# A change to a kernel

A Trainium2 kernel in raw Bass. Each change is traced through the code before it is run; then its result is given, and at the end why.

## The inputs

From the reference program:

~~~python
kernel_name = 'mk_decoder_postln_d2_seqx_r4_80c7e3'
~~~

The reference program's inputs, by name, type and shape:

~~~text
x: float32 [8, 256, 256]
ctx_1024: float32 [8, 120, 256]
L0_attn_kernel: float32 [3, 16, 256, 64]
L0_attn_WO: float32 [1, 1024, 256]
L0_xattn_Wq: float32 [256, 256]
L0_xattn_bq: float32 [256]
L0_xattn_Wk: float32 [256, 256]
L0_xattn_bk: float32 [256]
L0_xattn_Wv: float32 [256, 256]
L0_xattn_bv: float32 [256]
L0_xattn_Wo: float32 [256, 256]
L0_xattn_bo: float32 [256]
L0_ffn_w_gate: float32 [1024, 256]
L0_ffn_w_up: float32 [1024, 256]
L0_ffn_w_down: float32 [256, 1024]
L1_attn_ln1_g: float32 [256]
L1_attn_ln1_b: float32 [256]
L1_attn_ln2_g: float32 [256]
L1_attn_ln2_b: float32 [256]
L1_attn_Wq: float32 [256, 256]
L1_attn_bq: float32 [256]
L1_attn_Wk: float32 [256, 256]
L1_attn_bk: float32 [256]
L1_attn_Wv: float32 [256, 256]
L1_attn_bv: float32 [256]
L1_attn_Wi: float32 [256, 1]
L1_attn_bi: float32 [1]
L1_attn_Wf: float32 [256, 1]
L1_attn_bf: float32 [1]
L1_attn_Wo: float32 [256, 256]
L1_attn_bo: float32 [256]
L1_attn_W1: float32 [256, 768]
L1_attn_b1: float32 [768]
L1_attn_W2: float32 [768, 256]
L1_attn_b2: float32 [256]
L1_xattn_Wq: float32 [256, 256]
L1_xattn_bq: float32 [256]
L1_xattn_Wk1: float32 [256, 256]
L1_xattn_bk1: float32 [256]
L1_xattn_Wk2: float32 [256, 256]
L1_xattn_bk2: float32 [256]
L1_xattn_Wv1: float32 [256, 256]
L1_xattn_bv1: float32 [256]
L1_xattn_Wv2: float32 [256, 256]
L1_xattn_bv2: float32 [256]
L1_xattn_Wo: float32 [256, 256]
L1_xattn_bo: float32 [256]
L1_xattn_g0: float32 [256]
L1_xattn_beta0: float32 [256]
L1_xattn_g1: float32 [256]
L1_xattn_beta1: float32 [256]
L1_ffn_cn_w1: float32 [256, 256]
L1_ffn_cn_b1: float32 [256]
L1_ffn_cn_w2: float32 [256, 128]
L1_ffn_cn_b2: float32 [128]
L1_ffn_cn_w3: float32 [128, 64]
L1_ffn_cn_b3: float32 [64]
L1_ffn_cn_w4: float32 [64, 1]
L1_ffn_cn_b4: float32 [1]
L1_ffn_gc_w1: float32 [256, 128]
L1_ffn_gc_b1: float32 [128]
L1_ffn_gc_w2: float32 [128, 64]
L1_ffn_gc_b2: float32 [64]
L1_ffn_gc_w3: float32 [64, 1]
L1_ffn_gc_b3: float32 [1]
L1_ffn_adaptive_range: float32 [1]
~~~

## The kernel

This version passes the check below. Parts that the changes do not touch are left out, as marked.

~~~python
from contextlib import ExitStack
import concourse.bass as bass
from concourse import mybir
ALU = mybir.AluOpType
ACT = mybir.ActivationFunctionType
AX = mybir.AxisListType
F32 = mybir.dt.float32
BF16 = mybir.dt.bfloat16
P = 128
EPS = 1e-5
MAGIC = 12582912.0
COL_NAMES = ["L0_xattn_bq", "L0_xattn_bk", "L1_attn_ln1_g", "L1_attn_ln1_b", "L1_attn_ln2_g",
# ... lines 13 to 16 left out
             "L1_xattn_g1", "L1_xattn_beta1"]
SCALAR_NAMES = ["L1_attn_bf", "L1_attn_bi", "L1_ffn_cn_b4", "L1_ffn_gc_b3", "L1_ffn_adaptive_range"]
class Signal:
    def __init__(self, sem, per, before=0, stride=1):
        self.sem, self.per, self.before, self.stride = sem, per, before, stride
    def at(self, it, k):
        return it * self.per + self.before + self.stride * (k - 1) + 1
def first_pass(it):
    return isinstance(it, int) and it == 0
def decoder(nc, I, out):
    x = I["x"]
    B, S, D = x.shape
    H, DH0 = I["attn_q"].shape[1:]
    DH = D // H
    KD = D // P
    NB = 2
    M = I["ctx_turned"].shape[3] // NB
    NI = B // NB
    T = NB * S // P
    TS = S // P
    N = NB * S
    J = H * DH0 // P
    HC = P // DH
    F0 = I["ffn_gate"].shape[1]
    F1 = I["L1_attn_W1"].shape[1]
    C0, C1 = F0 // P, F1 // P
# ... lines 43 to 49 stand in the diff
        def sb(name, shape, dt=F32):
            return es.enter_context(nc.sbuf_tensor(name, shape, dt))
        def signal(name, per=1):
            return Signal(es.enter_context(nc.semaphore(name)), per)
        def signals(name, steps, each=1):
            sem = es.enter_context(nc.semaphore(name))
            return {n: Signal(sem, each * len(steps), each * i) for i, n in enumerate(steps)}
        def signal_rounds(name, steps, rounds=1):
            sem = es.enter_context(nc.semaphore(name))
            return [Signal(sem, rounds * len(steps), i, len(steps)) for i in range(len(steps))]
        PS = es.enter_context(nc.psum_tensor("PS", [P, 8, 512], F32))
        def bank(n):
            return PS[:, n, :]
        def bank16(n):
            return PS[:, n, :].bitcast(BF16)
        SCORE_X = (2, 0)
        TOKEN_X = (3, 6)
        WEIGH_X = (6, 6, 6, 1)
        ATTEND = (4, 5, 3, 6)
        SCORE_1 = (3, 4, 5, 6)
        MLP_OUT = (2, 1)
        QUERY_1 = (2, 0)
        BACK, OUT_1 = (0, 3), (1, 4)
        HIDDEN, CROSSED = (2, 6), (1, 0)
        TURN_BANK = {"x1": (0, 1), "h": (0, 1), "m": (0, 1), "x4": (0, 1), "z0": (0, 0), "c0": (1, 0)}
        VALUE_FILL = (7, 6, 7, 7, 7, 7, 7, 7)
# ... lines 76 to 151 left out
        V, Q, K, E, R = 0, 4096, 8192, 12288, 16384
# ... lines 153 to 226 left out
        state = (view(work, E, P, [KD, N]), view(x2_room, 0, P, [KD, N]))
# ... lines 228 to 232 left out
        twist = view(x1_room, 0, P, [NB, KD, S])
# ... lines 234 to 274 left out
        k0_done, k0_kept = signal("k0_done", J), signal("k0_kept", J)
# ... lines 276 to 298 left out
            "h_steps", ("max", "clip", "inverse", "later scale", "scale", "rounding"), T)
        h_q = signal("h_q", T)
        hq_turned, hq_kept = signal("hq_turned", T), signal("hq_kept", T)
        y3_done = signal("y3_done", TS)
        vm_done, vm_kept = signal("vm_done", TS), signal("vm_kept", TS)
        om_done, om_biased, om_kept = signal("om_done", TS), signal("om_biased", TS), signal("om_kept", TS)
        fi_done = signal("fi_done", NB)
        fi_exp, fi_ln = signal_rounds("fi_act_steps", ("exp", "ln"))
        fi_z, fi_abs, fi_min, fi_log, lf_ready, bias_ready = signal_rounds(
            "fi_dve_steps", ("z", "abs z", "min(z, 0)", "log sigmoid", "log f in columns", "bias"))
        frow_done, fcol_done = signal("frow_done", NB), signal("fcol_done")
        expo_done, decay_done = signal("expo_done", NB), signal("decay_done", NB)
        am_done = signal("am_done", T)
        den_done, dinv_done, gated_done = signal("den_done", T), signal("dinv_done", T), signal("gated_done", T)
        xm_done = signal("xm_done", T)
        z1_done, z1_kept, lm_done, mt_done = (signal(n, C1) for n in ("z1_done", "z1_kept", "lm_done", "mt_done"))
        xr_part, xr_done = signal("xr_part"), signal("xr_done")
        y4_done = signal("y4_done", TS)
        GX = NB * KD
        q1_done, q1_kept = signal("q1_done", NB), signal("q1_kept", NB)
        s1_done, m1_done, p1_done = (signal(n, GX * HC) for n in ("s1_done", "m1_done", "p1_done"))
        i1_done, v1p_done, av1_done = (signal(n, 2 * GX) for n in ("i1_done", "v1p_done", "av1_done"))
        o1_kept = signal("o1_kept", GX)
        o1_turned = signal("o1_turned", TS)
        z0g_done = signal("z0g_done", NB)
        y5_done, y5_biased = signal("y5_done", TS), signal("y5_biased", TS)
        x4b_done, z1g_done = signal("x4b_done"), signal("z1g_done", NB)
        x5_signed = signal("x5_signed", NB)
        CB = CYCLES * NB
        def in_turn(r, b):
            return 1 + [step for group in STEPS for step in group].index((b, r))
        hh1_done, hh1_kept, hh2_done, hh2_kept, hh3_done, hh3_kept = (
            signal(n, k) for n, k in (("hh1_done", NB), ("hh1_kept", CB), ("hh2_done", CB), ("hh2_kept", CB), ("hh3_done", CB),
                                      ("hh3_kept", CB)))
        tf_done, tf_tanh, cpl_done, twist_done = (signal(n, CB) for n in ("tf_done", "tf_tanh", "cpl_done", "twist_done"))
        st_done = [signal("st_done_%d" % b, CYCLES) for b in range(NB)]
        crossed_done = signal("crossed_done", NB)
        z_part_done, z_plain_done = ([signal("%s_%d" % (n, b), CYCLES - 1) for b in range(NB)] for n in ("z_part", "z_plain"))
        w_part_done, z_crossed_done = signal("w_part_done", NB), signal("z_crossed_done", NB)
        final_turned = signal("final_turned", NB)
        gg1_done, gg2_done, gg3_done = signal_rounds("gg_pe_steps", ("layer 1", "layer 2", "layer 3"), NB)
        gg1_kept, gg2_kept, gg3_tanh = signal_rounds("gg_act_steps", ("gelu 1", "gelu 2", "tanh"), NB)
        base_done = signal("base_done", NB)
        N_CONST = 12
        N_ZEROED = 1
        N_SMALL = 8
        N_COLS = 3
        blk = es.enter_context(nc.Block())
        def by_tile(w, k):
            return w.rearrange("(k p) n -> p k n", k=k)
        def load_x(sp, it):
            if not first_pass(it):
                sp.wait_ge(normed["1"].sem, normed["1"].at(it - 1, NB))
            sp.dma_start(xa[:, :, :], x[it * NB:(it + 1) * NB].rearrange("b (t p) d -> p (b t) d", p=P)).then_inc(x_in.sem, 16)
        def load_x_turned(sp, it):
            if not first_pass(it):
                sp.wait_ge(k0_done.sem, k0_done.at(it - 1, J))
            sp.dma_start(turned_x[:, :, :], I["x_turned"][it]).then_inc(xt_in.sem, 16)
        def load_ctx_turned(sp, it):
            if not first_pass(it):
                sp.wait_ge(k1_done.sem, k1_done.at(it - 1, 2))
            sp.dma_start(ctxt[:, :, :], I["ctx_turned"][it]).then_inc(ctx_in_s.sem, 16)
        def store(sp, it):
            sp.wait_ge(normed["out"].sem, normed["out"].at(it, NB))
            sp.dma_start(out[it * NB:(it + 1) * NB].rearrange("b (t p) d -> p (b t) d", p=P), y[:, :, :]).then_inc(out_sent.sem, 16)
# ... lines 364 to 410 left out
        def _(pe):
# ... lines 412 to 439 left out
            def values0(it, n):
# ... lines 441 to 443 left out
                elif n > 1:
# ... lines 445 to 460 left out
            def keys0(it, j, halves=(0, 1)):
                if 0 in halves:
                    if j == 0:
                        pe.wait_ge(q0_kept.sem, q0_kept.at(it, J))
                    elif j == 3:
                        pe.wait_ge(p1_done.sem, p1_done.at(it - 1, GX * HC))
                    elif j == 7:
                        pe.wait_ge(gg3_tanh.sem, gg3_tanh.at(it - 1, NB))
                    else:
                        pe.wait_ge(k0_kept.sem, k0_kept.at(it, 3 if j == 4 else j))
                for k in halves:
                    mm = pe.matmul(bank(KEY_FILL[j]), wk0[:, k, j * P:(j + 1) * P], turned_x[:, k, :],
                                   start=(k == 0), stop=(k == KD - 1))
                if 1 in halves:
                    mm.then_inc(k0_done.sem, 1)
# ... lines 476 to 492 left out
                    if j < 2:
                        pe.wait_ge(v0_kept.sem, 2 * T - 1 + j)
                    else:
                        pe.wait_ge(q0_kept.sem, j - 1)
                    for k in range(KD):
                        mm = pe.matmul(bank(7 - j % 2), wq0[:, k, j * P:(j + 1) * P], turned_x[:, k, :],
                                       start=(k == 0), stop=(k == KD - 1))
                    mm.then_inc(q0_done.sem, 1)
                pe.wait_ge(got["k0"].sem, 16)
                first_keys0(0)
            def first_keys0(j):
                if j < 2:
                    pe.wait_ge(q0_kept.sem, J - 1 + j)
                else:
                    pe.wait_ge(k0_kept.sem, j - 1)
                for k in range(KD):
                    mm = pe.matmul(bank(7 - j % 2), wk0[:, k, j * P:(j + 1) * P], turned_x[:, k, :],
                                   start=(k == 0), stop=(k == KD - 1))
                mm.then_inc(k0_done.sem, 1)
            def warm():
                pe.wait_ge(ones_ready.sem, 1)
                for n in range(10):
                    pe.matmul(bank(0)[:, 0:P], ones[:, :], ones[:, :], start=True, stop=True)
            def scores0(it, u, last=None):
                j, b = u // NB, u % NB
                if u == 0:
                    pe.wait_ge(q0_kept.sem, q0_kept.at(it, J))
                elif u == 1:
                    if last is not None:
                        pe.wait_ge(tf_tanh.sem, tf_tanh.at(last, in_turn(CYCLES - 1, 0)))
                else:
                    pe.wait_ge(p0_done.sem, p0_done.at(it, 2 * (u - 1)))
                if b == 0:
                    pe.wait_ge(k0_kept.sem, k0_kept.at(it, j + 1))
                for st in range(TS):
                    for hh in range(2):
                        rows = slice(hh * DH0, (hh + 1) * DH0)
                        mm = pe.matmul(bank(2 * (u % 2) + hh)[:, st * S:(st + 1) * S],
                                       q0[rows, j, b * S + st * P:b * S + (st + 1) * P],
                                       k0[rows, j, b, :], start=True, stop=True)
                        if st == TS - 1:
                            mm.then_inc(s0_done.sem, 1)
            def turn0(it, u, last=None):
                pe.wait_ge(n0_done.sem, n0_done.at(it, u + 1))
                if u > 0:
                    pe.wait_ge(t0_kept_v.sem, t0_kept_v.at(it, u))
                    pe.wait_ge(t0_kept_a.sem, t0_kept_a.at(it, u))
                elif last is not None:
                    pe.wait_ge(k0_kept.sem, k0_kept.at(it, J))
                for n in range(2 * TS * TS):
                    hh, tt, st = n // 4, n // 2 % 2, n % 2
                    for half in range(2):
                        rows = slice(64 * half, 64 * (half + 1))
                        mm = pe.transpose(bank(4 + half)[:, n * 64:(n + 1) * 64],
                                          e0[u % 3][rows, st, hh, tt * P:(tt + 1) * P], ident[rows, rows])
                        if n == 2 * TS * TS - 1:
                            mm.then_inc(t0_done.sem, 1)
            def weigh0(it, u, last):
                j, b = u // NB, u % NB
                if u == 0 and last is not None:
                    pe.wait_ge(summed["out"].sem, summed["out"].at(last, NB))
                elif u == 0:
# ... lines 555 to 618 left out
            def scores_x(it, n):
# ... lines 620 to 622 left out
                elif n % 4 == 0:
# ... lines 624 to 641 left out
            def weigh_x(it, m, then=None):
# ... lines 643 to 648 left out
                elif m < NB * KD - 1:
# ... lines 650 to 786 left out
                for kv in range(2):
                    for r in range(HP):
                        mm = pe.matmul(bank(2)[32 * r:32 * r + 32, g % 2 * S:(g % 2 + 1) * S], v1p[:, par, r, kv, :, :], e1[:, par, r, kv, :],
                                       start=(par == 0 and kv == 0), stop=(par == 1 and kv == 1))
                mm.then_inc(av1_done.sem, 1)
            def turn_back(it, b):
                pe.wait_ge(o1_kept.sem, o1_kept.at(it, KD * (b + 1)))
                for ts in range(TS):
                    for c in range(KD):
                        mm = pe.transpose(bank(BACK[b])[:, ts * D + c * P:ts * D + (c + 1) * P],
                                          o1[:, c, b * S + ts * P:b * S + (ts + 1) * P], ident[:, :])
                mm.then_inc(o1_turned.sem, 1)
            def out_1(it, b, halves=(0, 1)):
                pe.wait_ge(kept["z0"].sem, kept["z0"].at(it, b + 1))
                for ts in halves:
                    mm = project_rows(it, turned_a, c_w["Wo"], KD, D, TS * b + ts, OUT_1[b])
                if 1 in halves:
                    mm.then_inc(y5_done.sem, 1)
            def net_1(it, b):
                pe.wait_ge(kept["c0"].sem, kept["c0"].at(it, b + 1))
                project_columns(n_w1, b, HIDDEN[b], turned_a).then_inc(hh1_done.sem, 1)
            def net_1_crossed(it, b, halves=(0, 1)):
                for c in halves:
                    for k, lhs in enumerate((n_w1[:, 0, c * P:(c + 1) * P], n_w1_negated[:, c * P:(c + 1) * P])):
                        mm = pe.matmul(bank(CROSSED[b])[:, c * S:(c + 1) * S], lhs, turned_a[:, KD - 1 - k, b * S:(b + 1) * S],
                                       start=(k == 0), stop=(k == KD - 1))
                if 1 in halves:
                    mm.then_inc(crossed_done.sem, 1)
            def net_2(it, r, b):
                pe.wait_ge(hh1_kept.sem, hh1_kept.at(it, in_turn(r, b)))
                for k in range(KD):
                    mm = pe.matmul(bank(3 + b)[:, 0:S], n_w2[:, k, :], h1[:, k, b * S:(b + 1) * S],
                                   start=(k == 0), stop=(k == KD - 1))
                mm.then_inc(hh2_done.sem, 1)
            def net_3(it, r, b):
                pe.wait_ge(hh2_kept.sem, hh2_kept.at(it, in_turn(r, b)))
                pe.matmul(bank(3 + b)[0:G3, S:2 * S], n_w3[:, :], h2[:, b * S:(b + 1) * S], start=True, stop=True
                          ).then_inc(hh3_done.sem, 1)
            def net_4(it, r, b):
                pe.wait_ge(hh3_kept.sem, hh3_kept.at(it, in_turn(r, b)))
                pe.matmul(bank(3 + b)[:, 0:S], n_w4_wide[:, :], h3[:, b * S:(b + 1) * S], start=True, stop=True
                          ).then_inc(tf_done.sem, 1)
            def global_net_1(it, b, then):
                pe.wait_ge(kept["c0"].sem, kept["c0"].at(it, b + 1))
                if then is not None:
                    pe.wait_ge(k0_kept.sem, k0_kept.at(then, 4))
                for k in range(KD):
                    mm = pe.matmul(bank(5)[:, b:b + 1], g_w1[:, k, :], gsum[:, k, b:b + 1], start=(k == 0), stop=(k == KD - 1))
                mm.then_inc(gg1_done.sem, 1)
            def global_net_2(it, b):
                pe.wait_ge(gg1_kept.sem, gg1_kept.at(it, b + 1))
                pe.matmul(bank(5)[0:G3, 2 + b:3 + b], g_w2[:, :], gh1[:, b:b + 1], start=True, stop=True).then_inc(gg2_done.sem, 1)
            def global_net_3(it, b):
# ... lines 840 to 877 stand in the diff
                turn_final(it, 0, then)
                net_3(it, 2, 1)
                net_4(it, 2, 1)
            def turn_final(it, b, then=None):
                n = (7, 6)[b]
                pe.wait_ge(st_done[b].sem, st_done[b].at(it, CYCLES))
                if b == 0 and then is not None:
                    pe.wait_ge(k0_kept.sem, k0_kept.at(then, J - 1))
                for ts in range(TS):
                    for c in range(KD):
                        mm = pe.transpose(bank(n)[:, ts * D + c * P:ts * D + (c + 1) * P],
                                          turned_a[:, c, b * S + ts * P:b * S + (ts + 1) * P], ident[:, :])
                mm.then_inc(final_turned.sem, 1)
            def attn0(it, last=None, then=None):
                if last is None:
                    scores0(it, 1)
                    for j in range(1, 6):
                        first_keys0(j)
                    scores0(it, 2)
                    scores0(it, 3)
                    turn0(it, 0)
                    first_keys0(6)
                    first_keys0(7)
                    scores0(it, 4)
                    turn0(it, 1)
                    context0_keys(it)
                    scores0(it, 5)
                else:
                    keys0(it, J - 1, (0,))
                    scores0(it, 1, last)
                    keys0(it, J - 1, (1,))
# ... lines 909 to 1043 left out
            def cross1(it, then=None):
# ... lines 1045 to 1049 left out
                    queries0(then, 6, (1,))
                for n in range(0, GX * HC, 2):
                    scores_1(it, n)
                    if n == 0:
                        turn_normed(it, "x4", xs["4"], 1)
                    if then is not None and n == 2:
                        queries0(then, 7)
                    if n == 4:
                        queries_1(it, 1, (0,))
                    if n == 8:
                        queries_1(it, 1, (1,))
                    if n == 20:
                        turn_back(it, 0)
                    if then is not None and n in (12, 16, 20, 24):
                        keys0(then, (n - 12) // 8, (1 - n // 4 % 2,))
                    if n == 24:
                        turn_normed(it, "z0", aff, 0)
                    if n in (28, 30):
                        out_1(it, 0, ((n - 28) // 2,))
                    if n % HP == 2 and n > HP:
                        weigh_1(it, n // HP - 1)
                weigh_1(it, 2 * GX - 1)
                turn_back(it, 1)
                if then is not None:
                    keys0(then, 2)
                turn_normed(it, "z0", aff, 1)
# ... lines 1076 to 1083 stand in the diff
                ffn0(it, then)
                if first_pass(it):
                    pe.wait_ge(got["attn1"].sem, 16 * (4 + 2 * KD))
                    pe.wait_ge(got["x1"].sem, 16 * 2)
                    pe.wait_ge(got["ffn1"].sem, 16 * 7)
                    pe.wait_ge(small_ready.sem, N_SMALL)
                attn1(it, then)
                cross1(it, then)
                coupled_ffn(it, then)
            warm()
            project_first()
            pe.wait_ge(zeroed.sem, N_ZEROED)
            pe.wait_ge(w_scaled.sem, 1)
            scores0(0, 0)
            one_pass(0, then=1)
            for it in range(1, NI - 1):
                one_pass(it, last=it - 1, then=it + 1)
            one_pass(NI - 1, last=NI - 2)
            turn_final(NI - 1, 1)
        @blk.scalar
        def _(act):
            def keep(it, name, b, scale=None, bias=None):
                n = TURN_BANK[name][b]
                act.wait_ge(turned[name].sem, turned[name].at(it, b + 1))
                if scale is None:
                    op = act.copy(turned_a[:, :, b * S:(b + 1) * S], bank(n).rearrange("p (c s) -> p c s", c=KD))
# ... lines 1110 to 1126 left out
            def keep_k0(it, j):
                act.wait_ge(k0_done.sem, k0_done.at(it, j + 1))
                act.copy(k0[:, j, :, :].rearrange("p b s -> p (b s)"), bank(KEY_FILL[j])).then_inc(k0_kept.sem, 1)
# ... lines 1130 to 1156 left out
            def attn0(it, last=None):
# ... lines 1158 to 1174 left out
                else:
                    exp0(it, 0)
                    exp0(it, 1)
                    keep_k0(it, J - 1)
# ... lines 1179 to 1335 left out
            def cross1(it, then=None):
# ... lines 1337 to 1340 left out
                for n in range(GX * HC):
                    if n == 2:
                        keep(it, "x4", 1)
                    if n == 11:
                        keep_queries(it, 1, QUERY_1[1], q1, col["L1_xattn_bq"], q1_done, q1_kept)
                    m, par, r = n // HP, n // HP % 2, STEP_ROW[n % HP]
                    act.wait_ge(m1_done.sem, m1_done.at(it, n + 1))
                    if n % HP == 0:
                        if m > 1:
                            act.wait_ge(av1_done.sem, av1_done.at(it, m - 1))
                        if m > 1:
                            act.wait_ge(i1_done.sem, i1_done.at(it, m - 1))
                    for kv in range(2):
                        op = act.activation(e1[:, par, r, kv, :], bank(SCORE_1[r])[0:M, kv * S:(kv + 1) * S], ACT.Exp,
                                            bias=nmax1[:, par, r, kv:kv + 1], accum_out=sum1[:, par, r, kv:kv + 1])
                    op.then_inc(p1_done.sem, 1)
                    if then is not None and n == 3:
                        keep_q0(then, 7)
                    if then is not None and n in (18, 26):
                        keep_k0(then, (n - 18) // 8)
                    if n == 25:
                        keep(it, "z0", 0)
                load_table(ACT.Gelu)
                if then is not None:
                    keep_k0(then, 2)
# ... lines 1366 to 1372 stand in the diff
                    act.wait_ge(turned["c0"].sem, turned["c0"].at(it, b + 1))
                    for c in range(KD):
                        op = act.activation(turned_a[:, c, b * S:(b + 1) * S], bank(n)[:, c * S:(c + 1) * S], ACT.Identity,
                                            accum_out=gsum[:, c, b:b + 1])
                    op.then_inc(kept["c0"].sem, 1)
                def gelu_1(r, b):
                    if r == 0:
                        act.wait_ge(hh1_done.sem, hh1_done.at(it, b + 1))
                    else:
                        act.wait_ge(z_plain_done[b].sem, z_plain_done[b].at(it, r))
                    for c in range(KD):
                        op = act.activation(h1[:, c, b * S:(b + 1) * S],
                                            bank(HIDDEN[b])[:, c * S:(c + 1) * S] if r == 0 else z_plain[:, b, c, :], ACT.Gelu,
                                            bias=col["L1_ffn_cn_b1"][:, c:c + 1])
                    op.then_inc(hh1_kept.sem, 1)
                def gelu_2(r, b):
                    act.wait_ge(hh2_done.sem, hh2_done.at(it, in_turn(r, b)))
                    act.activation(h2[:, b * S:(b + 1) * S], bank(3 + b)[:, 0:S], ACT.Gelu,
                                   bias=col["L1_ffn_cn_b2"][:, 0:1]).then_inc(hh2_kept.sem, 1)
                def gelu_3(r, b):
                    act.wait_ge(hh3_done.sem, hh3_done.at(it, in_turn(r, b)))
                    act.activation(h3[:, b * S:(b + 1) * S], bank(3 + b)[0:G3, S:2 * S], ACT.Gelu, bias=n_b3[:, 0:1]
                                   ).then_inc(hh3_kept.sem, 1)
                def tanh_4(r, b):
                    act.wait_ge(tf_done.sem, tf_done.at(it, in_turn(r, b)))
                    act.activation(tf[:, b, :], bank(3 + b)[:, 0:S], ACT.Tanh, scale=0.5, bias=half_b4[:, 0:1]
                                   ).then_inc(tf_tanh.sem, 1)
                def global_1(b):
                    act.wait_ge(gg1_done.sem, gg1_done.at(it, b + 1))
                    act.activation(gh1[:, b:b + 1], bank(5)[:, b:b + 1], ACT.Gelu, scale=1.0 / S, bias=col["L1_ffn_gc_b1"][:, 0:1]
                                   ).then_inc(gg1_kept.sem, 1)
                def global_2(b):
                    act.wait_ge(gg2_done.sem, gg2_done.at(it, b + 1))
                    act.activation(gh2w[:, b, :], bank(5)[0:G3, 2 + b:3 + b].to_broadcast([G3, P]), ACT.Gelu, bias=g_b2[:, 0:1]
                                   ).then_inc(gg2_kept.sem, 1)
                def global_3(b):
                    act.wait_ge(gg3_done.sem, gg3_done.at(it, b + 1))
# ... lines 1410 to 1447 stand in the diff
            act.dma_start(cols[:, :], I["cols"]).then_inc(got["cols"].sem, 16)
            act.dma_start(n_b3[:, :], I["L1_ffn_cn_b3"].rearrange("(p c) -> p c", c=1)).then_inc(got["cols"].sem, 16)
            act.dma_start(g_b2[:, :], I["L1_ffn_gc_b2"].rearrange("(p c) -> p c", c=1)).then_inc(got["cols"].sem, 16)
            act.dma_start(scalars[:, :], I["scalars"].partition_broadcast(P)).then_inc(got["scalars"].sem, 16)
            def one_pass(it, last=None, then=None):
                attn0(it, last)
                cross0(it, then)
                ffn0(it, then)
                if first_pass(it):
                    act.wait_ge(small_ready.sem, N_SMALL)
                attn1(it, then)
                cross1(it, then)
                coupled_ffn(it, then)
            act.wait_ge(got["cols"].sem, 16 * N_COLS)
            keep_first()
            one_pass(0, then=1)
            for it in range(1, NI - 1):
                one_pass(it, last=it - 1, then=it + 1)
            one_pass(NI - 1, last=NI - 2)
        @blk.vector
        def _(dve):
            def norm_stats(it, name, src, b):
                for t in range(TS * b, TS * b + TS):
                    op = dve.bn_stats(stat[:, t, :], src(t))
                op.then_inc(stats[name].sem, 1)
# ... lines 1473 to 1787 left out
            def cross1(it):
# ... lines 1789 to 1855 left out
                    if n % HP == 1 and m:
                        scale_values(m - 1)
                    if n % HP == 3 and par == 0 and m > 1:
                        keep_o1(m // 2 - 1)
                    if n == GX // 2 * HC + 5:
                        stats_z0(0)
                        centre_z0(0)
                    if n == GX // 2 * HC + 7:
                        scale_z0(0)
                sum_z1(0)
                scale_values(2 * GX - 1)
                norm_summed(it, "z1", 0)
                keep_o1(GX - 1)
                centre_z1(0)
                stats_z0(1)
                centre_z0(1)
                scale_z0(1)
                sum_5(0)
                norm_summed(it, "5", 0)
                apply_norm(it, "5", of(res), xs["5"], 0)
                sign_5(0)
                sum_z1(1)
                norm_summed(it, "z1", 1)
                centre_z1(1)
                sum_5(1)
                norm_summed(it, "5", 1)
                apply_norm(it, "5", of(res), xs["5"], 1)
                sign_5(1)
            def coupling(it, r, b):
                n = in_turn(r, b)
                if r == 0:
                    dve.wait_ge(gg3_tanh.sem, gg3_tanh.at(it, b + 1))
                    dve.tensor_scalar(base[:, b:b + 1], gth[:, b:b + 1], reach7[:, 0:1], 0.1, ALU.mult, ALU.add
                                      ).then_inc(base_done.sem, 1)
                    dve.wait_ge(base_done.sem, base_done.at(it, b + 1))
                dve.wait_ge(tf_tanh.sem, tf_tanh.at(it, n))
                dve.tensor_scalar(cpl[:, b, :], tf[:, b, :], reach3[:, 0:1], base[:, b:b + 1], ALU.mult, ALU.add
                                  ).then_inc(cpl_done.sem, 1)
                dve.wait_ge(cpl_done.sem, cpl_done.at(it, n))
            def coupled(b):
                return cpl[:, b, :].unsqueeze(1).to_broadcast([P, KD, S])
            def in_bank(n):
                return bank(n).rearrange("p (c s) -> p c s", c=KD)
            def next_plain(it, r, b):
                if r == 0:
                    dve.wait_ge(crossed_done.sem, crossed_done.at(it, b + 1))
                    plain, crossed = in_bank(HIDDEN[b]), in_bank(CROSSED[b])
                else:
                    dve.wait_ge(z_crossed_done.sem, z_crossed_done.at(it, b + 1))
                    plain, crossed = z_plain[:, b, :, :], z_crossed[:, b, :, :]
                dve.tensor_tensor(z_part[:, b, :, :], crossed, coupled(b), ALU.mult).then_inc(z_part_done[b].sem, 1)
                dve.wait_ge(z_part_done[b].sem, z_part_done[b].at(it, r + 1))
                dve.tensor_tensor(z_plain[:, b, :, :], plain, z_part[:, b, :, :], ALU.add).then_inc(z_plain_done[b].sem, 1)
            def next_crossed(it, b):
                dve.wait_ge(z_plain_done[b].sem, z_plain_done[b].at(it, 1))
                dve.tensor_tensor(z_part[:, b, :, :], in_bank(HIDDEN[b]), coupled(b), ALU.mult).then_inc(w_part_done.sem, 1)
                dve.wait_ge(w_part_done.sem, w_part_done.at(it, b + 1))
                dve.tensor_tensor(z_crossed[:, b, :, :], in_bank(CROSSED[b]), z_part[:, b, :, :], ALU.subtract
                                  ).then_inc(z_crossed_done.sem, 1)
            def next_state(it, r, b):
                old = turned_a if r == 0 else state[r - 1]
                new = state[r] if r < CYCLES - 1 else turned_a
                h = slice(b * S, (b + 1) * S)
                if r > 0:
                    dve.wait_ge(st_done[b].sem, st_done[b].at(it, r))
                dve.tensor_tensor(twist[:, b, :, :], old[:, :, h], coupled(b), ALU.mult).then_inc(twist_done.sem, 1)
                dve.wait_ge(twist_done.sem, twist_done.at(it, in_turn(r, b)))
                dve.tensor_tensor(new[:, 0, h], old[:, 0, h], twist[:, b, 1, :], ALU.add)
                dve.tensor_tensor(new[:, 1, h], old[:, 1, h], twist[:, b, 0, :], ALU.subtract).then_inc(st_done[b].sem, 1)
            def coupled_ffn(it, then):
                coupling(it, 0, 0)
# ... lines 1927 to 1943 stand in the diff
                sum_out(it, 0)
                norm_summed(it, "out", 0)
                coupling(it, 2, 1)
                next_state(it, 2, 1)
            def sum_out(it, b):
                dve.wait_ge(final_turned.sem, final_turned.at(it, b + 1))
                final, start = bank((7, 6)[b]).rearrange("p (t d) -> p t d", t=TS), pair(xs["5"], b)
                for lo, hi in ((0, 64), (128, 256)):
                    dve.tensor_tensor(pair(res, b)[:, :, lo:hi], start[:, :, lo:hi], final[:, :, lo:hi], ALU.add)
                dve.scalar_tensor_tensor(out=pair(res, b)[:, :, 64:128], in0=start[:, :, 64:128], scalar=-1.0,
                                         in1=final[:, :, 64:128], op0=ALU.mult, op1=ALU.subtract
                                         ).then_inc(summed["out"].sem, 1)
            dve.memset(vxp[:, :, :, :, :], 0.0)
            dve.memset(v1p[:, :, :, :, :, :], 0.0).then_inc(zeroed.sem, 1)
            dve.wait_ge(zeroed.sem, 1)
            dve.wait_ge(ones_ready.sem, 1)
            dve.wait_ge(const_ready.sem, N_CONST)
            dve.wait_ge(got["cols"].sem, 16 * N_COLS)
            dve.wait_ge(got["scalars"].sem, 16)
            for dst, src, f in ((half_b4, b4, 0.5), (half_gb3, gb3, 0.5), (reach3, reach, 0.3), (reach7, reach, 0.7)):
                dve.tensor_scalar(dst[:, :], src[:, :], f, None, ALU.mult).then_inc(small_ready.sem, 1)
            for i, n in enumerate(("gate", "up", "down")):
                sum_weight(i, n)
            scale_weights()
            dve.wait_ge(w_scaled.sem, 2)
# ... lines 1969 to 2149 left out
~~~

## The check

Each version is built for the chip and then run in the instruction-level simulator with its race detector on. The run must end, and the outputs must be finite and agree with the reference within bounds. A version can fail by a data race, a semaphore race, a deadlock, NaN or inf, wrong values, a read of memory that it has not written, or a refusal by the build. The simulator fills memory that was never written with NaN and refuses most reads of bytes that still belong to an earlier tile.

## Change 1, to the kernel above

~~~diff
--- before.py
+++ after.py
@@ -43,7 +43,7 @@
     G2 = I["L1_ffn_cn_w2"].shape[1]
     G3 = I["L1_ffn_cn_w3"].shape[1]
     CYCLES = 3
-    STEPS = (((0, 0),), ((0, 1), (1, 0)), ((0, 2), (1, 1)), ((1, 2),))
+    STEPS = (((0, 0),), ((1, 0), (0, 1)), ((1, 1), (0, 2)), ((1, 2),))
     NC = NB * M
     W0 = 1.0 / (DH0 * DH0 * H)
     with ExitStack() as es:
@@ -840,38 +840,46 @@
                 pe.wait_ge(gg2_kept.sem, gg2_kept.at(it, b + 1))
                 pe.matmul(bank(5)[:, 4 + b:5 + b], gh2w[:, b, :], g_w3[:, :], start=True, stop=True).then_inc(gg3_done.sem, 1)
             def coupled_ffn(it, then=None):
-                def first_layer(b):
+                def turn_c0(b):
                     pe.wait_ge(x5_signed.sem, x5_signed.at(it, b + 1))
                     turn(it, "c0", xs["5"], b)
-                    net_1(it, b)
-                    global_net_1(it, b, then)
-                first_layer(0)
+                turn_c0(0)
+                if then is not None:
+                    keys0(then, 4)
+                net_1(it, 0)
+                global_net_1(it, 0, then)
                 net_1_crossed(it, 0)
                 net_2(it, 0, 0)
                 global_net_2(it, 0)
+                turn_c0(1)
                 net_3(it, 0, 0)
                 global_net_3(it, 0)
                 net_4(it, 0, 0)
-                first_layer(1)
-                net_2(it, 1, 0)
+                net_1(it, 1)
+                global_net_1(it, 1, then)
+                net_2(it, 0, 1)
                 net_1_crossed(it, 1)
-                net_2(it, 0, 1)
                 global_net_2(it, 1)
-                net_3(it, 1, 0)
                 net_3(it, 0, 1)
                 global_net_3(it, 1)
+                net_2(it, 1, 0)
+                net_4(it, 0, 1)
+                net_3(it, 1, 0)
+                if then is not None:
+                    keys0(then, 5, (0,))
                 net_4(it, 1, 0)
-                net_4(it, 0, 1)
-                if then is not None:
-                    keys0(then, 5)
+                if then is not None:
+                    keys0(then, 5, (1,))
+                net_2(it, 1, 1)
+                net_3(it, 1, 1)
                 net_2(it, 2, 0)
-                net_2(it, 1, 1)
+                net_4(it, 1, 1)
                 net_3(it, 2, 0)
-                net_3(it, 1, 1)
+                if then is not None:
+                    keys0(then, 6, (0,))
                 net_4(it, 2, 0)
-                net_4(it, 1, 1)
-                if then is not None:
-                    keys0(then, 6)
+                if then is not None:
+                    keys0(then, 6, (1,))
                     pe.wait_ge(z_crossed_done.sem, z_crossed_done.at(it, NB))
                     scores0(then, 0)
                 net_2(it, 2, 1)
@@ -1076,8 +1084,6 @@
                 if then is not None:
                     keys0(then, 3)
                 out_1(it, 1)
-                if then is not None:
-                    keys0(then, 4)
             def one_pass(it, last=None, then=None):
                 attn0(it, last, then)
                 cross0(it, then)
@@ -1366,7 +1372,6 @@
                 keep(it, "z0", 1)
                 if then is not None:
                     keep_k0(then, 3)
-                    keep_k0(then, 4)
             def coupled_ffn(it, then=None):
                 def keep_c0(b):
                     n = TURN_BANK["c0"][b]
@@ -1410,38 +1415,40 @@
                     act.activation(gth[:, b:b + 1], bank(5)[:, 4 + b:5 + b], ACT.Tanh, scale=0.5, bias=half_gb3[:, 0:1]
                                    ).then_inc(gg3_tanh.sem, 1)
                 keep_c0(0)
+                if then is not None:
+                    keep_k0(then, 4)
                 gelu_1(0, 0)
                 global_1(0)
                 gelu_2(0, 0)
                 global_2(0)
+                keep_c0(1)
                 gelu_3(0, 0)
                 global_3(0)
                 tanh_4(0, 0)
-                keep_c0(1)
-                gelu_1(1, 0)
                 gelu_1(0, 1)
                 global_1(1)
-                gelu_2(1, 0)
                 gelu_2(0, 1)
                 global_2(1)
-                gelu_3(1, 0)
+                gelu_1(1, 0)
                 gelu_3(0, 1)
                 global_3(1)
+                gelu_2(1, 0)
+                tanh_4(0, 1)
+                gelu_3(1, 0)
                 tanh_4(1, 0)
-                tanh_4(0, 1)
+                gelu_1(1, 1)
                 if then is not None:
                     keep_k0(then, 5)
+                gelu_2(1, 1)
                 gelu_1(2, 0)
-                gelu_1(1, 1)
+                gelu_3(1, 1)
                 gelu_2(2, 0)
-                gelu_2(1, 1)
+                tanh_4(1, 1)
                 gelu_3(2, 0)
-                gelu_3(1, 1)
                 tanh_4(2, 0)
-                tanh_4(1, 1)
+                gelu_1(2, 1)
                 if then is not None:
                     keep_k0(then, 6)
-                gelu_1(2, 1)
                 gelu_2(2, 1)
                 gelu_3(2, 1)
                 tanh_4(2, 1)
@@ -1927,17 +1934,17 @@
                 next_plain(it, 0, 0)
                 next_crossed(it, 0)
                 next_state(it, 0, 0)
+                coupling(it, 0, 1)
+                next_plain(it, 0, 1)
+                next_crossed(it, 1)
                 coupling(it, 1, 0)
                 next_plain(it, 1, 0)
-                coupling(it, 0, 1)
-                next_plain(it, 0, 1)
+                next_state(it, 0, 1)
                 next_state(it, 1, 0)
-                next_crossed(it, 1)
-                next_state(it, 0, 1)
+                coupling(it, 1, 1)
+                next_plain(it, 1, 1)
                 coupling(it, 2, 0)
                 next_state(it, 2, 0)
-                coupling(it, 1, 1)
-                next_plain(it, 1, 1)
                 next_state(it, 1, 1)
                 if then is not None:
                     max0(then, 0)
~~~

### Trace

1. Hunks in order.
 - STEPS: the order of (b, r) pairs, hence `in_turn(r, b)`. It numbers hh1_kept, hh2_done, hh2_kept, hh3_done, hh3_kept, tf_done, tf_tanh, cpl_done and twist_done.
 - PE `coupled_ffn`: net_1 to net_4 reordered, `turn_c0(1)` earlier, keys0(4) moved in, keys0(5) and keys0(6) split. Banks 0 to 6 and the key banks.
 - PE `one_pass` neighbourhood: keys0(4) removed after `out_1(it, 1)`.
 - ACT `cross1`: keep_k0(4) removed.
 - ACT `coupled_ffn`: keep_k0(4) added, gelu and tanh calls reordered, keep_k0(5) and keep_k0(6) moved.
 - DVE `coupled_ffn`: coupling, next_plain, next_crossed and next_state reordered.

2. New numbering. `in_turn` returns 1 plus the index of (b, r) in the flattened STEPS: (0,0), (1,0), (0,1), (1,1), (0,2), (1,2). Written as (r, b): (0,0)=1, (0,1)=2, (1,0)=3, (1,1)=4, (2,0)=5, (2,1)=6. In the old list (1,0)=2, (0,1)=3, (2,0)=4 and (1,1)=5. Each semaphore numbered this way counts CB = 3*2 = 6 per pass, so its increments must come in the new order on each producer.

3. PE producers against the numbering. net_2 calls: (0,0), (0,1), (1,0), (1,1), (2,0), (2,1), which is 1..6. net_3 calls: (0,0), (0,1), (1,0), (1,1), (2,0), (2,1). net_4 calls: (0,0), (0,1), (1,0), (1,1), (2,0), (2,1). All three agree, so hh2_done, hh3_done and tf_done are consistent.

4. ACT producers. gelu_1: (0,0), (0,1), (1,0), (1,1), (2,0), (2,1). gelu_2, gelu_3 and tanh_4 have the same sequence. hh1_kept, hh2_kept, hh3_kept and tf_tanh are therefore consistent.

5. Key counts. Does `global_net_1(it, 0, then)` with `k0_kept.at(then, 4)` still pass? The fourth k0_kept comes from keep_k0(3) in ACT `cross1`, before coupled_ffn, and PE issues keys0(3) before `out_1(it, 1)`. keys0(4) waits for count 3, and keep_k0(4) follows keep_c0(0) on ACT; on PE, keys0(4) follows `turn_c0(0)`. No cycle. keys0(5) waits for count 5, from keep_k0(4). Its second half is issued before net_2(1,1), and ACT runs keep_k0(5) after gelu_1(1,1) and before gelu_2(1,1), so that closes. keys0(6) waits for count 6, and keep_k0(6) follows gelu_1(2,1), whose input z_plain_done[1] at 2 comes from DVE next_plain(1,1). KEY_FILL is left out, so the key banks cannot be checked for overlap.

6. Early `turn_c0(1)`: bank 0 is `TURN_BANK["c0"][1]`, and net_1_crossed(it, 0) uses CROSSED[0] = bank 1 and net_1(it, 0) uses bank 2. Does it overwrite the b=1 half of turned_a while out_1(it, 1) reads it? keep_c0(1) waits for turned["c0"], whose transposes follow out_1(it, 1) on PE; the Trainium skill says MATMULs complete in program order. The later write of bank 0 by net_1_crossed(it, 1) follows net_1(it, 1), which waited for kept["c0"] at 2, so ACT's read of bank 0 is finished.

7. Banks 3 and 4: net_2(1,0) writes bank 3 columns 0:S. Its wait hh1_kept at 3 comes from gelu_1(1,0), which waited for z_plain_done[0] at 1, which needed cpl and so tf_tanh 1. The read by tanh_4(0,0) is over. net_4(0,1) is in bank 4 after hh3_kept 2. The b=0 and b=1 chains stay in separate banks.

8. DVE coupling order: (0,0), (0,1), (1,0), (1,1), (2,0), (2,1), which gives cpl_done 1..6 as waited. next_plain and next_crossed count per b: z_plain_done[0] gets (0,0), (1,0) and z_plain_done[1] gets (0,1), (1,1). w_part_done and z_crossed_done get b=0 and then b=1. Consistent.

9. DVE next_state order. After the diff the calls are next_state(0,0), next_state(0,1), next_state(1,0), then `coupling(it, 1, 1)`, `next_plain(it, 1, 1)`, `coupling(it, 2, 0)`, `next_state(it, 2, 0)`, `next_state(it, 1, 1)`, and next_state(2,1) at the end. Does twist_done follow 1..6? Each call runs `.then_inc(twist_done.sem, 1)` and then `dve.wait_ge(twist_done.sem, twist_done.at(it, in_turn(r, b)))`. Pass 0:
 - (0,0): count 1, waits for 1.
 - (0,1): count 2, waits for 2.
 - (1,0): count 3, waits for 3.
 - (2,0): count 4, waits for in_turn(2,0) = 5.
 The fifth increment is in next_state(1,1), which is later on this same DVE queue.

10. Could something else supply the fifth increment? twist_done is a signal of CB = 6 per pass, and the six next_state calls already supply exactly six; a further one would break `at(it, ...)` in pass 1. All coupled_ffn calls are printed. The vector queue is strict FIFO by the Trainium skill's PSUM page, and a wait on it holds everything behind it. The old numbering had (2,0)=4 and (1,1)=5, which matched this call order, but the new STEPS swapped them and these two calls kept their order.

11. Consequence: DVE stops in pass 0 at twist_done >= 5 with the value 4. st_done[0] never reaches 3, so PE stays in turn_final(it, 0), and the stores never come. coupling(2,0), reached before it, needs tf_tanh 5, which PE and ACT deliver without DVE's later work: gelu_1(2,0) needs z_plain_done[0] at 2, already issued. The stop is at the twist wait itself.

12. Weighing: the self-wait is certain on every schedule. A race on an unseen key bank is only possible and nothing printed shows one. The forecast is a hang in the first pass.

Verdict before the run: it deadlocks (chance of passing: 2 in 100).

### Result

The version failed with a data race.

~~~text
PsumBankConflict: PSUM bank conflict (core 0): PE WRITE(PS) and the earlier Activation READ(PS) both use PSUM bank 5, partitions 0-31, and nothing orders them: the earlier instruction is Activation instruction #290 and engine PE is only synchronized with Activation instructions through #289.
Prior Instruction I-6466 : ACT Activation wait:S[gg_pe_steps]>=3 out=[dt.float32@gth_set:[[2, 128], [1, 1]]] in=[dt.float32@PS_set+2564:[[4096, 128], [1, 1]], dt.float32@half_gb3_set:[[1, 128], [1, 1]], 0.5, 0] func=ActivationFunctionType.Tanh  update:S[gg_act_steps]++1
Current Instruction I-1595 :  PE Matmult wait:S[k0_kept]>=12 out=[dt.float32@PS_set+2561:[[4096, 128], [1, 1]]] in=[dt.float32@gsum_set+1:[[4, 128], [1, 1]], dt.float32@late_set+7936:[[8192, 128], [1, 128]]] start_tensor_calc=True stop_tensor_calc=False tile_size=(128, 128) tile_position=(0, 0) 
~~~

## Trying a fix

The message names ACT `global_3(0)`, instruction #290, reading bank 5 at 2564 (column 4), and PE `global_net_1(it, 1, then)` writing 2561 (column 1) after its wait for `k0_kept` >= 12. Before the change `keep_c0(1)` followed `global_3(0)`, so PE's wait for `kept["c0"]` at 2 covered that read. Moving `keep_c0(1)` ahead leaves only `net_4(it, 0, 0)`'s wait for `gelu_3(0, 0)`, which matches #289. The write needs a wait for `gg3_tanh` at b, placed in `global_net_1`, where the bank is reused. `keep_c0(1)` can then stay early. The deadlock of trace step 9 is separate and lies later in the pass: `next_state(it, 2, 0)` waits for twist_done 5 when the count is 4. Those two calls must follow the new STEPS.

~~~diff
--- before.py
+++ after.py
@@ -828,4 +828,6 @@
                           ).then_inc(tf_done.sem, 1)
             def global_net_1(it, b, then):
+                if b > 0:
+                    pe.wait_ge(gg3_tanh.sem, gg3_tanh.at(it, b))
                 pe.wait_ge(kept["c0"].sem, kept["c0"].at(it, b + 1))
                 if then is not None:
@@ -1945,6 +1947,6 @@
                 next_plain(it, 1, 1)
                 coupling(it, 2, 0)
+                next_state(it, 1, 1)
                 next_state(it, 2, 0)
-                next_state(it, 1, 1)
                 if then is not None:
                     max0(then, 0)
~~~

`gg3_tanh.at(0, 1)` is 3, the increment of `global_3(0)`; its input comes from `global_net_3(it, 0)`, already issued on PE, so no cycle arises. The next increment, from `global_1(1)`, needs the matmul behind the wait. With the swap, twist_done counts 1 to 6 in call order, and `next_state(it, 1, 1)` needs only st_done[1] at 1. The remaining risk is an ordering in left-out lines that rested on the old sequence, such as a key bank. Chance of passing: 85 in 100.

The patched version passed the check.

The version with both edits passed. That fits a cure of the race and of the hang in trace step 9, but neither hunk was run alone, and nothing was run on a chip. The early `turn_c0(1)` and `keep_c0(1)` stay; the write of column 1 now waits for the first tanh, which the shared bank requires. No other printed place needs mending.

## Why change 1 failed

The rule comes from the message and from the Trainium skill's PSUM page: two engines may not touch one bank and quadrant at once, even at disjoint columns. Before the change, `global_3(0)` stood ahead of `keep_c0(1)` in ACT's queue, so PE's wait for `kept["c0"]` at 2 covered its read. The page reports PSUM_COLLISION and wrong reads, so a chip is exposed whenever the two overlap; how often they would is not run.

For the hang: a wait on an in-order queue for a count that only a later instruction of that queue supplies never ends.

The trace in hindsight. Steps 5 to 7 looked at the key counts and banks 0, 3 and 4, but no step checked bank 5, although step 5 quoted `global_net_1(it, 0, then)`. Step 6 followed the early `turn_c0(1)` only through the banks around it and `turned_a`. Listing ACT work before and after the move of `keep_c0(1)` shows that `kept["c0"]` at 2 no longer covers `global_3(0)`, which now comes after it, while `bank(5)[:, b:b + 1]` and `bank(5)[:, 4 + b:5 + b]` share a bank. Step 12's "nothing printed shows one" spoke of key banks and left this one out.

The hang of steps 9 to 11 recounts correctly, but it lies later in pass 0, so the race was met first; the hang itself is not run. The patched version lacks it, because its two swapped calls follow the new STEPS.

To carry over. When a release on one engine is moved earlier, list every read and write that its semaphore used to cover by queue order, in every PSUM bank the waiting engine touches next. Compare by bank and quadrant, not by column, even after another certain fault has been found.
